# A change to a kernel

A Trainium2 kernel in raw Bass. Each change is traced through the code before it is run; then its result is given, and at the end why.

## The inputs

The reference program's inputs, by name, type and shape:

~~~text
L0_attn_a_x: float32 [8, 256, 128]
L0_attn_a_Wr: float32 [128, 128]
L0_attn_a_Wk: float32 [128, 128]
L0_attn_a_Wv: float32 [128, 128]
L0_attn_a_Wo: float32 [128, 128]
L0_attn_a_decay: float32 [128]
L0_attn_a_ln_w: float32 [128]
L0_attn_b_rotation_params: float32 [16, 8]
L0_attn_b_entangle_params: float32 [16, 8]
L0_ffn_gate_w: float32 [128, 8]
L0_ffn_gate_b: float32 [8]
L0_ffn_w1: float32 [8, 128, 256]
L0_ffn_b1: float32 [8, 256]
L0_ffn_w2: float32 [8, 256, 128]
L0_ffn_b2: float32 [8, 128]
L1_attn_a_time_decay: float32 [16, 1]
L1_attn_a_time_first: float32 [16, 1]
L1_attn_a_time_mix: float32 [1, 1, 128]
L1_attn_a_Wk: float32 [128, 128]
L1_attn_a_Wv: float32 [128, 128]
L1_attn_a_Wr: float32 [128, 128]
L1_attn_a_Wo: float32 [128, 128]
L1_attn_b_A_log: float32 [128, 16]
L1_attn_b_W_xdt: float32 [64, 128]
L1_attn_b_b_xdt: float32 [64]
L1_attn_b_W_dt: float32 [128, 64]
L1_attn_b_b_dt: float32 [128]
L1_attn_b_W_B: float32 [16, 128]
L1_attn_b_b_B: float32 [16]
L1_attn_b_W_C: float32 [16, 128]
L1_attn_b_b_C: float32 [16]
L1_attn_b_D: float32 [128]
L1_ffn_gamma: float32 [128]
L1_ffn_beta: float32 [128]
L1_ffn_w_q: float32 [2048, 128]
L1_ffn_keys: float32 [8, 32, 2, 128]
L1_ffn_key_in: float32 [1024, 128]
L1_ffn_key_out: float32 [1024, 128]
~~~

## The kernel

This version passes the check below. Parts that the changes do not touch are left out, as marked.

~~~python
import concourse.bass as bass
from concourse import mybir
from contextlib import ExitStack
F32 = mybir.dt.float32
F32R = mybir.dt.float32r
BF16 = mybir.dt.bfloat16
F16 = mybir.dt.float16
U32 = mybir.dt.uint32
ALU = mybir.AluOpType
ACT = mybir.ActivationFunctionType
AX = mybir.AxisListType
B, T, D = 8, 256, 128
N = B * T
NT = N // 128
CW = 512
NC = N // CW
BPC = CW // T
HEADS, HD = 16, 8
E, HID, TOPE = 8, 256, 2
HT = HID // 128
NS, DTR = 16, 64
# ... lines 22 to 26 left out
W_STEP, W_ROWS = 32, 96
SPLITS = 7
(V_ROT, V_ENT, V_MIX, V_BDT, V_D, V_GAMMA, V_BETA, V_BXDT, V_BBC) = range(9)
def chunk(c, w=CW):
    return slice(c * w, (c + 1) * w)
# ... lines 32 to 35 left out
class Norm:
    def __init__(self, k, sem, name):
# ... lines 38 to 43 left out
        self.z_ready = sem(name + "_z_ready")
    def pe(self, e):
# ... lines 46 to 53 left out
            e.matmul(k.bank[NC + c % 2][:, :], k.mean[:, :], k.sq[:, c % 2, :],
                     start=True, stop=True).then_inc(self.var_ready, 1)
        centre(0)
        centre(1)
        for c in range(NC):
            var(c)
# ... lines 60 to 66 stand in the diff
            e.wait_ge(self.centred_ready, c + 1)
            if c >= 2:
                e.wait_ge(self.var_ready, c - 1)
            e.activation(k.sq[:, c % 2, :], k.bank[c][:, :], ACT.Square).then_inc(self.square_ready, 1)
        square(0)
        square(1)
        for c in range(NC):
            e.wait_ge(self.var_ready, c + 1)
            e.activation(k.logv[:, c % 2, :], k.bank[NC + c % 2][:, :], ACT.Ln,
                         bias=k.eps_ln[:, 0:1]).then_inc(self.log_ready, 1)
            if c + 2 < NC:
                square(c + 2)
            e.wait_ge(self.log_ready, c + 1)
            if c >= 2:
# ... lines 81 to 86 stand in the diff
        e.tensor_tensor(k.zT[:, chunk(c)], k.bank[c][:, :], k.rstd[:, c % 2, :],
                        ALU.mult).then_inc(self.z_ready, 1)
    def dve(self, e):
        for c in range(NC):
            self.dve_chunk(e, c)
CUT = 12
def high_part(e, dst, src):
    return e.tensor_scalar(dst.bitcast(U32), src.bitcast(U32), CUT, CUT, ALU.logical_shift_right, ALU.logical_shift_left)
def product(e, out, w, x, start=True, stop=True):
    pairs = ((0, 0), (0, 1), (1, 0))
    for i, (a, b) in enumerate(pairs):
# ... lines 98 to 111 left out
    def sem(name):
        sems.append(nc.alloc_semaphore(name=f"{name}_{k.stage}"))
        return sems[-1]
    return ctx, sb, sem
def load_the_rest(e, t, k, raw):
    e.dma_start(raw.w1[:, :, :], t["L0_ffn_w1"].rearrange("e c h -> c e h")).then_inc(raw.experts_loaded, 16)
    e.dma_start(raw.w2[:, :, :], t["L0_ffn_w2"].rearrange("e (s p) c -> p (e s) c", p=128)).then_inc(raw.experts_loaded, 16)
    for j, name in enumerate(("L1_attn_a_Wk", "L1_attn_a_Wv", "L1_attn_a_Wr", "L1_attn_a_Wo")):
# ... lines 120 to 162 left out
def copy_groups(e, engine, k, groups, which, packed, done):
    for g in which:
# ... lines 165 to 169 left out
        if engine == "scalar":
            e.activation(dst, src, ACT.Copy).then_inc(done, 1)
        else:
            e.tensor_copy(dst, src).then_inc(done, 1)
def setup(nc, k, t, raw):
    ctx, sb, sem = phase(nc, k)
    with ctx:
# ... lines 177 to 181 left out
        with nc.Block() as block:
# ... lines 183 to 188 left out
            def _(e):
                for j, name in enumerate(("L0_attn_a_Wr", "L0_attn_a_Wk", "L0_attn_a_Wv", "L0_attn_a_Wo")):
                    e.dma_start(raw.w0[:, j, :], t[name]).then_inc(raw.w0_loaded, 16)
                for r, name in enumerate(("L0_attn_a_decay", "L0_attn_a_ln_w")):
# ... lines 193 to 224 left out
def prepare(nc, k, raw):
    ctx, sb, sem = phase(nc, k)
    with ctx:
# ... lines 228 to 235 left out
        with nc.Block() as block:
            @block.gpsimd
            def _(e):
                e.wait_ge(raw.small_loaded, 16 * 17)
                for r in (32, 64):
                    e.tensor_copy(raw.small[r:r + 1, 3, :].rearrange("o (h d) -> o h d", h=HEADS),
                                  along(raw.by_head[r:r + 1, :], HD)).then_inc(spread, 1)
# ... lines 243 to 261 left out
            def _(e):
                copy_groups(e, "scalar", k, groups, range(1, len(groups), 2), packed, copied_act)
                e.wait_ge(multiplied, 1)
                e.activation(k.M[:, :], k.bank[7][:, :], ACT.Copy).then_inc(copied_act, 1)
            @block.vector
            def _(e):
                copy_groups(e, "vector", k, groups, range(0, len(groups), 2), packed, copied)
                e.wait_ge(copied, 3)
                e.tensor_scalar(k.qscale[:, :], k.vec(V_ROT), k.vec(V_ENT), float(1.0 / HD ** 0.5),
                                ALU.mult, ALU.mult).then_inc(fold, 1)
                e.tensor_scalar(k.one_minus_mix[:, :], k.vec(V_MIX), -1.0, 1.0, ALU.mult, ALU.add).then_inc(fold, 1)
# ... lines 273 to 276 left out
    ctx, sb, sem = phase(nc, k)
# ... lines 278 to 301 left out
def decay_attention(nc, k, t, raw):
    ctx, sb, sem = phase(nc, k)
    with ctx:
        ln = Norm(k, sem, "a0")
        dec = sb("dec", [128, 1])
        keep = sb("keep", [128, CW])
# ... lines 308 to 317 left out
        lg_ready, rs_ready, yn_ready, o_ready, x_done = sem("lg_ready"), sem("rs_ready"), sem("yn_ready"), sem("o_ready"), sem("x_done")
        w_cut, w_split, w2_high, w_turned, w_ready = sem("w_cut"), sem("w_split"), sem("w2_high"), sem("w_turned"), sem("w_ready")
        with nc.Block() as block:
# ... lines 321 to 333 left out
            def _(e):
                ln.pe(e)
# ... lines 336 to 340 left out
                for c in range(NC):
                    e.wait_ge(ln.z_ready, c + 1)
# ... lines 343 to 354 left out
                for c in range(NC):
                    e.wait_ge(yn_ready, c + 1)
                    if c >= 2:
                        e.wait_ge(x_done, c - 1)
# ... lines 359 to 361 left out
            def _(e):
                ln.act(e)
                e.wait_ge(w_ready, 1)
                e.activation(dec[:, :], k.vec0[:, 0:1], ACT.Sigmoid).then_inc(dec_ready, 1)
                for c in range(NC):
                    e.wait_ge(proj, 3 * c + 1)
                    e.activation(ksb[:, chunk(c)], k.bank[5][:, :], ACT.Copy).then_inc(k_ready, 1)
# ... lines 369 to 383 left out
                e.activation(k.w2h[:, :, :, :].rearrange("p e s c -> p (e s) c"), raw.w2cut[:, :, :], ACT.Copy).then_inc(w2_high, 1)
            @block.vector
            def _(e):
                ln.dve(e)
# ... lines 388 to 396 left out
                e.memset(keep[:, :], 1.0).then_inc(prep, 1)
                e.tensor_scalar(dec[:, :], dec[:, :], 1e-7, None, ALU.max).then_inc(prep, 1)
                e.wait_ge(prep, 4)
                e.tensor_scalar(keep[:, :], keep[:, :], dec[:, 0:1], None, ALU.mult).then_inc(prep, 1)
                e.wait_ge(prep, 5)
                e.tensor_tensor_scan(scale[:, :], keep[:, 0:T], first[:, :], 0.0, ALU.mult, ALU.add).then_inc(prep, 1)
                e.wait_ge(prep, 6)
                for b in range(BPC):
                    e.tensor_scalar(clipm[:, b * T:(b + 1) * T], scale[:, :], 1e10, 1.0, ALU.mult, ALU.min).then_inc(prep, 1)
                    e.memset(keep[:, b * T:b * T + 1], 0.0).then_inc(prep, 1)
# ... lines 407 to 411 left out
                for c in range(NC):
# ... lines 413 to 418 left out
                    e.tensor_tensor_scan(state[:, c % 2, :], keep[:, :], kvm[:, c % 2, :], 0.0,
                                         ALU.mult, ALU.add).then_inc(step, 1)
# ... lines 421 to 425 left out
                for c in range(NC + 1):
# ... lines 427 to 431 left out
                    if c >= 1:
                        e.wait_ge(o_ready, c)
                        e.tensor_tensor(k.xT[:, chunk(c - 1)], k.bank[(c - 1) % 2][:, :], k.xT[:, chunk(c - 1)],
                                        ALU.add).then_inc(x_done, 1)
def mixture(nc, k):
    ctx, sb, sem = phase(nc, k)
    with ctx:
        ln = Norm(k, sem, "moe")
# ... lines 440 to 445 left out
        part = sb("part", [128, NT, W_ROWS])
# ... lines 447 to 456 left out
        expert_done, x_done = sem("expert_done"), sem("x_done")
# ... lines 458 to 460 left out
        AHEAD = 3
        W0, GATE, SUM = 4, 6, 6
        def wait(e, s, v):
            if not (isinstance(v, int) and v <= 0):
                e.wait_ge(s, v)
# ... lines 466 to 470 left out
        with nc.Block() as block:
            @block.gpsimd
            def _(e):
                e.memset(part[:, :, :], 0.0).then_inc(zeroed, 1)
# ... lines 475 to 494 left out
            def _(e):
                ln.pe(e)
                for c in range(NC):
                    e.wait_ge(ln.z_ready, c + 1)
# ... lines 499 to 502 left out
                def first(c, x):
                    for s in range(HT):
                        j = x * HT + s
                        wait(e, h_ready, c * JT + (j - 3))
                        if isinstance(c, int) and s == 0:
# ... lines 508 to 515 left out
                def second(c, x):
                    if x == 0:
                        wait(e, x_done, c)
# ... lines 519 to 530 left out
                for x in range(1, AHEAD):
                    first(0, x)
                e.wait_ge(split, SPLITS)
                for c in range(NC):
                    for q in range(4):
                        mm = e.transpose(k.bank[W0 + c][0:W_ROWS, q * 128:(q + 1) * 128], part[:, 4 * c + q, :], k.ident[:, :])
# ... lines 537 to 542 left out
                def body(c):
                    end = isinstance(c, int) and c == NC - 1
                    for x in range(E):
                        if not (end and x + AHEAD >= E):
                            first(c + (x + AHEAD) // E, (x + AHEAD) % E)
# ... lines 548 to 552 left out
            def _(e):
                ln.act(e)
# ... lines 555 to 561 left out
                def round_high(c, x):
                    for s in range(HT):
                        wait(e, high_ready, c * JT + x * HT + s + 1)
                        wait(e, expert_done, c * E + (x - 3))
                        e.activation(hh[:, x % 4, s, :], hcut[:, x % 4, s, :], ACT.Copy).then_inc(hh_ready, 1)
# ... lines 567 to 575 left out
                for c in range(NC):
                    e.wait_ge(turned, c + 1)
                    e.activation(partT16[:, chunk(c)], k.bank[W0 + c][0:W_ROWS, :], ACT.Copy).then_inc(turned_act, 1)
                def body(c):
                    end = isinstance(c, int) and c == NC - 1
                    for x in range(E):
                        round_high(c, x)
                        if not (end and x + AHEAD >= E):
                            relu(c + (x + AHEAD) // E, (x + AHEAD) % E)
                every_chunk(e, body)
            @block.vector
            def _(e):
                for c in range(NC):
                    ln.dve_chunk(e, c)
                    e.wait_ge(ln.z_ready, c + 1)
# ... lines 591 to 601 left out
                e.tensor_reduce(total[:, :], ex[:, :, :], AX.X, ALU.add).then_inc(g, 1)
# ... lines 603 to 620 left out
                e.tensor_tensor(picked[:, :, :], picked[:, :, :], picked2[:, :, :], ALU.add).then_inc(g, 1)
# ... lines 622 to 625 left out
                for s in range(3):
                    dst = part[:, :, s * W_STEP:s * W_STEP + E]
# ... lines 628 to 638 left out
                def add(c):
                    e.wait_ge(expert_done, (c + 1) * E)
                    e.tensor_tensor(k.xT[:, bass.ds(c * CW, CW)], k.bank[SUM][:, :], k.xT[:, bass.ds(c * CW, CW)],
                                    ALU.add).then_inc(x_done, 1)
                def body(c):
                    for x in range(E):
# ... lines 645 to 654 left out
                        if x == 0 and not (isinstance(c, int) and c == 0):
                            add(c - 1)
                every_chunk(e, body)
                add(NC - 1)
PARTS = 3
RUNS_OF_PARTS = ((0, 0, 3), (3, 0, 2), (5, 0, 1)), ((0, 0, 3), (3, 1, 2), (5, 2, 1))
QK_ROWS = 6 * HD
HC = HD + 1
# ... lines 663 to 669 stand in the diff
    for b in range(B):
        step(b, b % 2)
def head_attention(nc, k):
    ctx, sb, sem = phase(nc, k)
    with ctx:
        ln = Norm(k, sem, "hd")
        q = sb("q", [128, 2, CW])
        rest = sb("rest", [128, 2, CW])
        parts = sb("parts", [128, NC, 2, 3, CW], BF16)
        kept = nc.dram_tensor("attention_parts", (2, HEADS, PARTS, HD, N), BF16, kind="Internal").ap()
        slots = sb("slots", [128, SLOTS, 2, HALF, T], BF16)
        V = sb("V", [128, NT, HEADS, HD + 1])
        m = sb("m", [128, 2, HEADS])
        negm, nrest = sb("negm", [HEADS, T]), sb("nrest", [HEADS, T])
        mparts = sb("mparts", [HEADS, 2, MAX_ROWS, T], BF16)
        P = sb("P", [128, 2, 2, 2, T])
        Vh = sb("Vh", [128, 2, 2, HEADS, CB])
        both = sb("both", [128, 2, T])
        recip, o = sb("recip", [128, 2 * HEADS]), sb("o", [128, 2, D])
        q_ready, hi_ready, rest_ready, mid_ready, lo_ready = sem("q_ready"), sem("hi_ready"), sem("rest_ready"), sem("mid_ready"), sem("lo_ready")
# ... lines 690 to 696 stand in the diff
        recip_ready, o_ready, o_turned, x_done = sem("recip_ready"), sem("o_ready"), sem("o_turned"), sem("x_done")
        G1, G2 = 16, 8
        LOADS = 2 * 2 * 3
        MAX_LOADS = 2 * MAX_ROWS
        MAX_GROUPS = (3, 3, 3, 3, 2, 2, 0, 0)
        def wait(e, s, v):
            if not (isinstance(v, int) and v <= 0):
                e.wait_ge(s, v)
# ... lines 705 to 716 stand in the diff
                        for w in range(2):
                            for to, part, n in RUNS_OF_PARTS[w]:
                                e.dma_start(slots[64 * a + to * HD:64 * a + (to + n) * HD, u, w, :, :],
                                            kept[w, HALF * a:HALF * (a + 1), part:part + n, :, b * T:(b + 1) * T]
                                            .rearrange("h s d t -> (s d) h t")).then_inc(slot_loaded[u], 16)
                def maxima(b):
                    u = b % SLOTS
                    e.wait_ge(mparts_ready, b + 1)
                    for a in range(2):
                        for s in range(MAX_ROWS):
# ... lines 727 to 756 stand in the diff
                        e.wait_ge(mid_ready, n + 1)
                        e.tensor_tensor(parts[:, c, w, 2, :], rest[:, n % 2, :], parts[:, c, w, 1, :],
                                        ALU.subtract).then_inc(lo_ready, 1)
# ... lines 760 to 765 stand in the diff
                        for s in range(2):
                            e.tensor_copy(Vh[:, u, j, :, :].rearrange("p (c s) x -> p s c x", s=2)[:, s, :, s * HC:(s + 1) * HC],
                                          V[:, bass.ds(2 * b + j, 1), :, :].rearrange("p a (c s) d -> p s (a c) d", s=2)[:, s, :, :])\
                                .then_inc(vh_ready, 1)
# ... lines 770 to 793 stand in the diff
                    e.activation(both[:, :, :], k.bank[6].rearrange("p (r t) -> p r t", r=2),
                                 ACT.Copy).then_inc(both_ready, 1)
                def step(b, u):
                    for g in range(G2):
                        if g == 1 and not (isinstance(b, int) and b == 0):
                            both_out(b - 1)
                        wait(e, s2_ready, b * G2 + g + 1)
                        wait(e, pv_group, b * G2 + g - 1)
# ... lines 802 to 805 left out
                both_out(B - 1)
            @block.tensor
            def _(e):
                ln.pe(e)
                for c in range(NC):
                    e.wait_ge(ln.z_ready, c + 1)
                    if c >= 2:
                        e.wait_ge(v_ready, c - 1)
# ... lines 814 to 816 left out
                    mm.then_inc(v_turned, 1)
                e.wait_ge(v_ready, NC)
                def scores_for_max(b, n):
                    u, a, m0, i = b % SLOTS, n % 2, 2 * (n // 2 % 4), n // 8
                    if n == 0:
                        e.wait_ge(slot_loaded[u], 16 * LOADS * (b // SLOTS + 1))
                    wait(e, max_ready, b * G1 + n - 1)
                    for x in range(2):
                        mm = e.matmul(k.bank[a][:, x * T:(x + 1) * T],
                                      slots[64 * a:64 * a + QK_ROWS, u, 0, m0 + x, i * 128:(i + 1) * 128],
                                      slots[64 * a:64 * a + QK_ROWS, u, 1, m0 + x, :], start=True, stop=True)
# ... lines 828 to 834 stand in the diff
                def scores(b, g):
                    u = b % SLOTS
                    if g == 0:
                        e.wait_ge(max_loaded[u], 16 * MAX_LOADS * (b // SLOTS + 1))
                    wait(e, p_ready, b * G2 + g - 1)
                    for j in range(2):
                        for a in range(2):
                            rows = slice(64 * a, 64 * a + QK_ROWS + MAX_ROWS)
                            mm = e.matmul(k.psum[:, 2 + 2 * (g % 2) + a, j * T:(j + 1) * T],
                                          slots[rows, u, 1, head(g, a), j * 128:(j + 1) * 128],
                                          slots[rows, u, 0, head(g, a), :], start=True, stop=True)
                    mm.then_inc(s2_ready, 1)
                def values(b, u, g):
                    wait(e, p_ready, b * G2 + g + 1)
# ... lines 849 to 851 left out
                    for j in range(2):
                        for a in range(2):
                            h = head(g, a)
                            c = h // 2
                            mm = e.matmul(k.bank[6][c * CB:(c + 1) * CB, a * T:(a + 1) * T], Vh[:, u, j, HALF * a + h, :],
                                          P[:, g % 2, a, j, :], start=(g % 4 == 0 and j == 0), stop=(g % 4 == 3 and j == 1))
# ... lines 858 to 864 stand in the diff
                            mm = e.transpose(k.bank[7][:, (2 * i + r) * 128:(2 * i + r + 1) * 128],
                                             both[:, r, i * 128:(i + 1) * 128], k.ident[:, :])
                    mm.then_inc(both_turned, 1)
                def turn_out(b):
                    wait(e, o_ready, b + 1)
# ... lines 870 to 914 stand in the diff
                        e.wait_ge(hi_ready, n + 1)
                        if n >= 2:
# ... lines 917 to 922 stand in the diff
                        if g == 0:
                            wait(e, mt_ready, b)
                        h = HALF * (g % 2) + 2 * (g // 2 % 4)
                        e.tensor_reduce(m[:, g // 8, h:h + 2],
                                        k.bank[g % 2].rearrange("p (a t) -> p a t", a=2), AX.X, ALU.max)\
                            .then_inc(max_ready, 1)
                        between(g)
                    e.wait_ge(mt_ready, b + 1)
                    i = 5 * b
                    e.tensor_scalar(negm[:, :], k.bank[7][0:HEADS, 0:T], -1.0, None, ALU.mult).then_inc(mstep, 1)
                    e.wait_ge(mstep, i + 1)
                    if b >= 2:
                        e.wait_ge(max_loaded[(b - 2) % SLOTS], 16 * MAX_LOADS * ((b - 2) // SLOTS + 1))
                    e.tensor_copy(mparts[:, u, 0, :], negm[:, :]).then_inc(mstep, 1)
                    e.wait_ge(mstep, i + 2)
                    e.tensor_tensor(nrest[:, :], negm[:, :], mparts[:, u, 0, :], ALU.subtract).then_inc(mstep, 1)
                    e.wait_ge(mstep, i + 3)
                    e.tensor_copy(mparts[:, u, 1, :], nrest[:, :]).then_inc(mstep, 1)
                    e.wait_ge(mstep, i + 4)
                    e.tensor_tensor(mparts[:, u, 2, :], nrest[:, :], mparts[:, u, 1, :], ALU.subtract).then_inc(mstep, 1)
                    e.wait_ge(mstep, i + 5)
                    e.sem_inc(mparts_ready, 1)
                def normalise(b):
                    e.wait_ge(both_turned, b + 1)
                    out = k.bank[7].rearrange("p (a x) -> p a x", x=CB)[:, :, 0:2 * HC].rearrange("p a (s d) -> p a s d", d=HC)
                    e.reciprocal(recip[:, :].rearrange("p (a s) -> p a s", s=2), out[:, :, :, HD]).then_inc(recip_ready, 1)
                    e.wait_ge(recip_ready, b + 1)
                    wait(e, o_turned, b)
                    e.tensor_tensor(o[:, :, :].rearrange("p i (h s d) -> p (i h) s d", s=2, d=HD), out[:, :, :, 0:HD],
                                    along(recip[:, :].rearrange("p (a s) -> p a s", s=2), HD), ALU.mult).then_inc(o_ready, 1)
                def add(b):
# ... lines 954 to 968 stand in the diff
def time_mix_attention(nc, k):
    ctx, sb, sem = phase(nc, k)
    with ctx:
        ln = Norm(k, sem, "a1")
        mixed, xm = sb("mixed", [128, 2, CW]), sb("xm", [128, 2, CW])
        w = sb("w", [128, 1])
        now = sb("now", [128, 1])
        keep = sb("keep", [128, CW])
# ... lines 977 to 982 left out
        w1_ready, w_ready, prep, step, kv_ready, y_ready, o_ready, x_done = sem("w1_ready"), sem("w_ready"), sem("prep"), sem("step"), sem("kv_ready"), sem("y_ready"), sem("o_ready"), sem("x_done")
# ... lines 984 to 988 left out
        with nc.Block() as block:
            @block.gpsimd
            def _(e):
                e.memset(floor[:, :], 1e-16).then_inc(floor_set, 1)
                for c in range(NC):
# ... lines 994 to 999 left out
                    e.tensor_tensor(o[:, :, 1:T], a[:, :, 1:T], p[:, :, 0:T - 1], ALU.add).then_inc(den_ready, 1)
# ... lines 1001 to 1005 left out
            def _(e):
                ln.pe(e)
                def out(c):
                    e.wait_ge(y_ready, c + 1)
                    if c >= 1:
                        e.wait_ge(x_done, c)
# ... lines 1012 to 1023 left out
            def _(e):
                ln.act(e)
# ... lines 1026 to 1030 left out
                def mixed_in(c):
                    e.wait_ge(ln.z_ready, c + 1)
                    if c >= 2:
                        e.wait_ge(mix_ready, 2 * (c - 1))
                    e.activation(mixed[:, c % 2, :], k.zT[:, chunk(c)], ACT.Copy, scale=k.vec(V_MIX)).then_inc(mixed_ready, 1)
# ... lines 1036 to 1062 left out
            def _(e):
                ln.dve(e)
                e.wait_ge(w_ready, 1)
                e.memset(keep[:, :], 1.0).then_inc(prep, 1)
                e.wait_ge(prep, 1)
                e.tensor_scalar(keep[:, :], keep[:, :], w[:, 0:1], None, ALU.mult).then_inc(prep, 1)
                e.wait_ge(prep, 2)
                for b in range(BPC):
                    e.memset(keep[:, b * T:b * T + 1], 0.0).then_inc(prep, 1)
                e.wait_ge(prep, 2 + BPC)
                def mix(c):
# ... lines 1074 to 1078 left out
                    e.scalar_tensor_tensor(out=o[:, :, 1:T], in0=z[:, :, 0:T - 1], scalar=k.one_minus_mix[:, 0:1],
                                           in1=a[:, :, 1:T], op0=ALU.mult, op1=ALU.add).then_inc(mix_ready, 1)
                    e.wait_ge(mix_ready, 2 * c + 2)
                    e.sem_inc(xm_ready, 1)
                def add(c):
                    e.wait_ge(o_ready, c + 1)
                    e.tensor_tensor(k.xT[:, chunk(c)], k.bank[7][:, :], k.xT[:, chunk(c)], ALU.add).then_inc(x_done, 1)
                mix(0)
                for c in range(NC):
# ... lines 1088 to 1097 left out
                    e.tensor_tensor_scan(past_k[:, u, :], keep[:, :], ek[:, u, :], 0.0, ALU.mult, ALU.add).then_inc(step, 1)
                    if c:
                        add(c - 1)
                    e.wait_ge(kv_ready, c + 1)
                    e.tensor_tensor_scan(past_kv[:, u, :], keep[:, :], kv[:, u, :], 0.0, ALU.mult, ALU.add).then_inc(step, 1)
# ... lines 1103 to 1107 left out
                    e.scalar_tensor_tensor(out=o[:, :, 1:T], in0=a[:, :, 1:T], scalar=now[:, 0:1],
                                           in1=p[:, :, 0:T - 1], op0=ALU.mult, op1=ALU.add).then_inc(step, 1)
# ... lines 1110 to 1114 left out
                add(NC - 1)
def state_space(nc, k):
    ctx, sb, sem = phase(nc, k)
    with ctx:
        ln = Norm(k, sem, "ss")
# ... lines 1120 to 1124 left out
        parts = sb("parts", [6 * NS, N], BF16)
# ... lines 1126 to 1130 left out
        xdt_mm, xdt_ready, dt_mm, bc_mm, v_ready, neg_ready = sem("xdt_mm"), sem("xdt_ready"), sem("dt_mm"), sem("bc_mm"), sem("v_ready"), sem("neg_ready")
        ex_ready, log_ready, dt_ready, dtu_ready = sem("ex_ready"), sem("log_ready"), sem("dt_ready"), sem("dtu_ready")
        bc_ready, hi_ready, rest_ready, mid_ready, parts_ready = sem("bc_ready"), sem("hi_ready"), sem("rest_ready"), sem("mid_ready"), sem("parts_ready")
        b_mm, c_mm, bs_ready, ab_ready, bu_ready = sem("b_mm"), sem("c_mm"), sem("bs_ready"), sem("ab_ready"), sem("bu_ready")
        h_ready, hc_ready, y_mm, zd_ready, x_done, a_now_ready = sem("h_ready"), sem("hc_ready"), sem("y_mm"), sem("zd_ready"), sem("x_done"), sem("a_now_ready")
        pick_ready, mid_moved, restart = sem("pick_ready"), sem("mid_moved"), sem("restart")
        def wait(e, s, v):
            if not (isinstance(v, int) and v <= 0):
                e.wait_ge(s, v)
# ... lines 1140 to 1149 left out
        with nc.Block() as block:
            @block.gpsimd
            def _(e):
# ... lines 1153 to 1161 left out
                for c in range(NC):
                    u = c % 2
                    e.wait_ge(mid_ready, c + 1)
                    e.tensor_tensor(parts[4 * NS:6 * NS, chunk(c)], bc_rest[:, u, :], bc_mid[:, u, :], ALU.subtract).then_inc(parts_ready, 1)
# ... lines 1166 to 1174 left out
            def _(e):
                ln.pe(e)
                def project(c):
                    e.wait_ge(ln.z_ready, NC if c == 0 else c + 1)
# ... lines 1179 to 1184 left out
                for c in range(NC):
# ... lines 1186 to 1188 left out
                    if c >= 2:
                        e.wait_ge(v_ready, c - 1)
# ... lines 1191 to 1193 left out
                e.wait_ge(v_ready, NC)
# ... lines 1195 to 1197 left out
                def spread_b(n, c):
                    wait(e, bs_ready, n * NC + c - 1)
                    n, c = n + c // NC, c % NC
                    e.matmul(k.bank[c % 2][:, :], row_of(n), parts[:, chunk(c)], start=True, stop=True).then_inc(b_mm, 1)
                def spread_c(n, c):
                    wait(e, hc_ready, n * NC + c - 1)
                    n, c = n + c // NC, c % NC
                    e.matmul(k.bank[2 + c % 2][:, :], row_of(n + NS), parts[:, chunk(c)], start=True, stop=True).then_inc(c_mm, 1)
                def state(n, s):
                    end = isinstance(n, int) and n == NS - 1
                    for c in range(NC):
# ... lines 1209 to 1213 left out
                        e.matmul(k.bank[4 + c][:, :], k.ident[:, :], hc[:, c, :], start=isinstance(n, int) and n == 0,
# ... lines 1215 to 1222 left out
            def _(e):
                ln.act(e)
                e.activation(k.A[:, :], k.A[:, :], ACT.Exp).then_inc(A_step, 1)
                e.wait_ge(set_up, 1)
                def rows_in(c):
# ... lines 1228 to 1233 left out
                    if c >= 2:
                        e.wait_ge(rest_ready, c - 1)
                    e.activation(bc[:, u, :], k.bank[4 + u][0:2 * NS, :], ACT.Identity, bias=k.vec(V_BBC)[0:2 * NS, :]).then_inc(bc_ready, 1)
                    e.wait_ge(bc_ready, c + 1)
                    e.activation(parts[0:2 * NS, chunk(c)], bc[:, u, :], ACT.Copy).then_inc(hi_ready, 1)
                def softplus(c):
                    u = c % 2
                    e.wait_ge(rest_ready, c + 1)
# ... lines 1242 to 1244 left out
                    e.activation(bc_mid[:, u, :], bc_rest[:, u, :], ACT.Copy).then_inc(mid_ready, 1)
# ... lines 1246 to 1256 left out
                def state(n, s):
                    wait(e, a_now_ready, n + 1)
                    for c in range(NC):
# ... lines 1260 to 1262 left out
                        e.activation(Bs[:, c, :], k.bank[c % 2][:, :], ACT.Copy).then_inc(bs_ready, 1)
# ... lines 1264 to 1268 left out
            def _(e):
                e.wait_ge(picked, 4)
                e.tensor_copy(pick[:, :, :], along(one_of[:, :], 128)).then_inc(pick_ready, 1)
                ln.dve(e)
                e.wait_ge(A_step, 1)
                e.tensor_scalar(k.A[:, :], k.A[:, :], -1.0, None, ALU.mult).then_inc(A_step, 1)
                def steps_in(c):
                    u = c % 2
                    e.wait_ge(hi_ready, c + 1)
                    if c >= 2:
                        e.wait_ge(parts_ready, c - 1)
                    e.tensor_tensor(bc_rest[:, u, :], bc[:, u, :], parts[0:2 * NS, chunk(c)], ALU.subtract).then_inc(rest_ready, 1)
                    e.wait_ge(dt_mm, c + 1)
                    e.tensor_scalar(v[:, u, :], k.bank[2 + u][:, :], k.vec(V_BDT), None, ALU.add).then_inc(v_ready, 1)
                    e.wait_ge(v_ready, c + 1)
                    e.scalar_tensor_tensor(out=neg[:, u, :], in0=v[:, u, :], scalar=-1.0, in1=v[:, u, :],
                                           op0=ALU.mult, op1=ALU.min).then_inc(neg_ready, 1)
                def steps_out(c):
                    u = c % 2
                    e.wait_ge(mid_ready, c + 1)
                    e.tensor_copy(parts[2 * NS:4 * NS, chunk(c)], bc_mid[:, u, :]).then_inc(mid_moved, 1)
                    e.wait_ge(log_ready, c + 1)
                    e.scalar_tensor_tensor(out=dt[:, chunk(c)], in0=v[:, u, :], scalar=0.0, in1=neg[:, u, :],
                                           op0=ALU.max, op1=ALU.add).then_inc(dt_ready, 1)
# ... lines 1293 to 1302 left out
                def state(n, s):
                    if not (isinstance(n, int) and n == NS - 1):
                        column(n + 1, 1 - s)
                    for c in range(NC):
# ... lines 1307 to 1310 left out
                        e.tensor_tensor_scan(h[:, c, :], Ab[:, c, :], Bu[:, c, :], 0.0, ALU.mult, ALU.add).then_inc(h_ready, 1)
# ... lines 1312 to 1318 left out
                for c in range(NC):
                    e.scalar_tensor_tensor(out=k.zT[:, chunk(c)], in0=k.zT[:, chunk(c)], scalar=k.vec(V_D),
                                           in1=k.xT[:, chunk(c)], op0=ALU.mult, op1=ALU.add).then_inc(zd_ready, 1)
                for c in range(NC):
                    e.wait_ge(zd_ready, c + 1)
                    e.wait_ge(y_mm, (NS - 1) * NC + c + 1)
                    e.tensor_tensor(k.xT[:, chunk(c)], k.bank[4 + c][:, :], k.zT[:, chunk(c)], ALU.add).then_inc(x_done, 1)
# ... lines 1326 to 1335 left out
def product_keys(nc, k):
    ctx, sb, sem = phase(nc, k)
    with ctx:
        ln = Norm(k, sem, "pk")
# ... lines 1340 to 1367 left out
        rows_ready, oh_ready, outer_mm, wg_ready, out_mm, x_done, settled, folded = sem("rows_ready"), sem("oh_ready"), sem("outer_mm"), sem("wg_ready"), sem("out_mm"), sem("x_done"), sem("settled"), sem("folded")
        high_out, joined = sem("high_out"), sem("joined")
        def wait(e, s, v):
            if not (isinstance(v, int) and v <= 0):
                e.wait_ge(s, v)
# ... lines 1373 to 1384 left out
        with nc.Block() as block:
            @block.tensor
            def _(e):
# ... lines 1388 to 1423 left out
                def out(p):
                    wait(e, wg_ready, 2 * p + 2)
                    wait(e, x_done, p)
# ... lines 1427 to 1429 left out
                e.wait_ge(ln.z_ready, NC)
# ... lines 1431 to 1444 left out
            def _(e):
# ... lines 1446 to 1451 left out
                def sims_out(p):
                    wait(e, topi_ready, p)
                    for t in range(2):
                        wait(e, a_mm, sim_use(p) + t + 1)
                        e.activation(sims[:, t, :], k.bank[A0 + t][:, :], ACT.Copy).then_inc(a_used, 1)
# ... lines 1457 to 1462 left out
                def numbers(p):
                    wait(e, topi_ready, p + 1)
                    wait(e, cand_key_ready, p)
                    e.activation(topf[:, 0, :, :], topi[:, 0, :, :], ACT.Copy, scale=float(NK)).then_inc(topf_ready, 1)
                    e.activation(topf[:, 1, :, :], topi[:, 1, :, :], ACT.Copy).then_inc(topf_ready, 1)
                def positions(p):
                    wait(e, pos_ready, p + 1)
                    wait(e, hit_ready, p)
                    e.activation(posf[:, :, :].rearrange("p b a -> p a b"), pos[:, :, :], ACT.Copy).then_inc(posf_ready, 1)
# ... lines 1472 to 1475 left out
                def parts_out(p):
                    wait(e, split_i_ready, p + 1)
                    wait(e, turned, p)
                    e.activation(split[:, :, :], split_i[:, :, :], ACT.Copy).then_inc(split_ready, 1)
# ... lines 1480 to 1482 left out
                    e.activation(shareT[:, 0, :], k.bank[TB][:, 256:384], ACT.Copy).then_inc(turned_out_part, 1)
                    e.activation(highT[:, :], k.bank[TB][:, 128:256], ACT.Copy).then_inc(turned_out_part, 1)
                    e.activation(lowT[:, :], k.bank[TB][:, 0:128], ACT.Copy).then_inc(turned_out, 1)
                def highs_out(p, a):
                    for q in range(2):
# ... lines 1488 to 1490 left out
                        e.activation(high_part_of[:, q, :, :, :],
                                     k.psum[:, O0 + 2 * q:O0 + 2 * q + 2, :].rearrange("p b (n s t j) -> p s t j (b n)", s=2, t=2, j=HI)[:, 0],
                                     ACT.Copy).then_inc(high_out, 1)
                sims_out(0)
                e.activation(low_no[:, :, :], along(k.iota_f[:, :], OW), ACT.Copy).then_inc(low_made, 1)
# ... lines 1496 to 1552 left out
            def _(e):
                for c in range(NC):
                    ln.dve_chunk(e, c)
                    e.wait_ge(ln.z_ready, c + 1)
# ... lines 1557 to 1565 left out
                e.tensor_scalar(bn_bias[:, :], bn_bias[:, :], k.vec(V_BETA), None, ALU.add).then_inc(bn, 1)
                e.wait_ge(bn, 5)
                def normalise(p):
                    wait(e, a_mm, sim_use(p - 1) + 2 if not (isinstance(p, int) and p == 0) else 0)
                    e.tensor_scalar(xn[:, :], k.zT[:, bass.ds(p * PW, PW)], bn_scale[:, 0:1], bn_bias[:, 0:1],
                                    ALU.mult, ALU.add).then_inc(xn_ready, 1)
# ... lines 1572 to 1606 left out
                def pick(p):
# ... lines 1608 to 1616 left out
                    while left > 2:
                        half = left // 2
                        e.tensor_tensor(hit[:, 0:half, :, :], hit[:, 0:half, :, :], hit[:, left - half:left, :, :], ALU.add).then_inc(folded, 1)
# ... lines 1620 to 1622 left out
                def experts(p):
                    wait(e, folded, FOLDS * (p + 1))
                    e.tensor_tensor(expert_i[:, :].rearrange("p (h k) -> p k h", k=TOPK), hit[:, 0, :, :], hit[:, 1, :, :],
                                    ALU.add).then_inc(expert_i_ready, 1)
# ... lines 1627 to 1631 left out
                    e.tensor_reduce(total[:, :], ex[:, :, :], AX.X, ALU.add).then_inc(total_ready, 1)
# ... lines 1633 to 1657 left out
                def join(p, a):
                    if a == 0:
                        wait(e, out_mm, p)
                    for q in range(2):
                        n = QUARTERS * p + 2 * a + q
                        wait(e, high_out, n + 1)
                        e.tensor_tensor(weights(a)[:, :, :, q * QW:(q + 1) * QW],
                                        k.psum[:, O0 + 2 * q:O0 + 2 * q + 2, :].rearrange("p b (n s t j) -> p s t j (b n)", s=2, t=2, j=HI)[:, 1],
                                        high_part_of[:, q, :, :, :], ALU.add).then_inc(joined, 1)
# ... lines 1667 to 1672 left out
                def add(p):
                    wait(e, out_mm, p + 1)
                    e.tensor_tensor(k.xT[:, bass.ds(p * PW, PW)], k.bank[XB][:, 0:PW], k.xT[:, bass.ds(p * PW, PW)],
                                    ALU.add).then_inc(x_done, 1)
# ... lines 1677 to 1720 left out
        k.bank = [k.psum[:, i, :] for i in range(8)]
# ... lines 1722 to 1774 left out
~~~

## The check

Each version is built for the chip and then run in the instruction-level simulator with its race detector on. The run must end, and the outputs must be finite and agree with the reference within bounds. A version can fail by a data race, a semaphore race, a deadlock, NaN or inf, wrong values, a read of memory that it has not written, or a refusal by the build. The simulator fills memory that was never written with NaN and refuses most reads of bytes that still belong to an earlier tile.

## Change 1, to the kernel above

~~~diff
--- before.py
+++ after.py
@@ -60,7 +60,7 @@
             if c + 2 < NC:
                 centre(c + 2)
         e.wait_ge(self.log_ready, NC)
-    def act(self, e):
+    def act(self, e, after=lambda c: None):
         k = self.k
         e.preload_act_table_set("natural_log_exp_and_others")
         def square(c):
@@ -81,6 +81,7 @@
                 e.wait_ge(self.z_ready, c - 1)
             e.activation(k.rstd[:, c % 2, :], k.logv[:, c % 2, :], ACT.Exp,
                          scale=-0.5).then_inc(self.rstd_ready, 1)
+            after(c)
     def dve_chunk(self, e, c):
         k = self.k
         e.wait_ge(self.rstd_ready, c + 1)
@@ -663,7 +664,9 @@
 COLS, CB = 4, 32
 MAX_ROWS = 3
 HALF = HEADS // 2
-SLOTS = 3
+SLOTS = 4
+AHEAD = 2
+ONE_PAIR = 1.0 + 0x3F80 / 2 ** 23
 def head(g, a):
     return g ^ (2 * a)
 def per_batch(e, step):
@@ -690,7 +693,7 @@
         parts_kept = [sem(f"parts_kept{c}") for c in range(NC)]
         slot_loaded = [sem(f"slot_loaded{u}") for u in range(SLOTS)]
         max_loaded = [sem(f"max_loaded{u}") for u in range(SLOTS)]
-        v_turned, v_ready, ones_set = sem("v_turned"), sem("v_ready"), sem("ones_set")
+        v_turned, v_ready, ones_set, v_ones = sem("v_turned"), sem("v_ready"), sem("ones_set"), sem("v_ones")
         s1_ready, max_ready, mt_ready, mstep, mparts_ready = sem("s1_ready"), sem("max_ready"), sem("mt_ready"), sem("mstep"), sem("mparts_ready")
         s2_ready, p_ready, pv_group = sem("s2_ready"), sem("p_ready"), sem("pv_group")
         vh_zero, vh_ready, both_ready, both_turned = sem("vh_zero"), sem("vh_ready"), sem("both_ready"), sem("both_turned")
@@ -705,12 +708,12 @@
         with nc.Block() as block:
             @block.sync
             def _(e):
-                def keep(c):
-                    e.wait_ge(lo_ready, 2 * (c + 1))
-                    for w in range(2):
-                        for part in range(PARTS):
-                            e.dma_start(kept[w, :, part if w == 0 else PARTS - 1 - part, :, chunk(c)],
-                                        parts[:, c, w, part, :]).then_inc(parts_kept[c], 16)
+                def keep_first():
+                    for part, ready in enumerate((hi_ready, mid_ready, lo_ready)):
+                        e.wait_ge(ready, 2)
+                        for w in range(2):
+                            e.dma_start(kept[w, :, part if w == 0 else PARTS - 1 - part, :, chunk(0)],
+                                        parts[:, 0, w, part, :]).then_inc(parts_kept[0], 16)
                 def load(b):
                     u = b % SLOTS
                     for a in range(2):
@@ -727,30 +730,29 @@
                             r = 64 * a + QK_ROWS + s
                             e.dma_start(slots[r:r + 1, u, 0, :, :],
                                         mparts[HALF * a:HALF * (a + 1), b % 2, s, :]).then_inc(max_loaded[u], 16)
-                keep(0)
+                keep_first()
                 e.wait_ge(ones_set, 2)
                 e.wait_ge(parts_kept[0], 16 * 2 * PARTS)
                 load(0)
-                keep(1)
                 load(1)
-                keep(2)
                 e.wait_ge(parts_kept[1], 16 * 2 * PARTS)
                 load(2)
-                keep(3)
                 maxima(0)
+                maxima(1)
+                load(3)
                 for c in range(2, NC):
                     e.wait_ge(parts_kept[c], 16 * 2 * PARTS)
-                for b in range(B - 1):
-                    maxima(b + 1)
-                    if b + SLOTS < B:
-                        e.wait_ge(s2_ready, (b + 1) * G2)
-                        load(b + SLOTS)
+                for b in range(B - AHEAD):
+                    if b + SLOTS <= B and b:
+                        e.wait_ge(s2_ready, b * G2)
+                        load(b + SLOTS - 1)
+                    maxima(b + AHEAD)
             @block.gpsimd
             def _(e):
-                for a in range(2):
-                    e.memset(slots[64 * a + 32:64 * a + 64, :, 1, :, :], 1.0).then_inc(ones_set, 1)
-                e.wait_ge(ones_set, 2)
-                e.memset(V[:, :, :, :], 1.0).then_inc(ones_set, 1)
+                e.memset(V[:, :, :, HD:HD + 1], 1.0).then_inc(v_ones, 1)
+                e.wait_ge(v_ones, 1)
+                e.memset(slots[32:64, :, 1, :, :].bitcast(F32), ONE_PAIR).then_inc(ones_set, 1)
+                e.wait_ge(ones_set, 1)
                 for c in range(NC):
                     for w in range(2):
                         n = 2 * c + w
@@ -760,6 +762,7 @@
                 e.memset(Vh[:, :, :, :, :], 0.0).then_inc(vh_zero, 1)
                 e.wait_ge(vh_zero, 1)
                 e.wait_ge(v_ready, NC)
+                e.wait_ge(v_ones, 1)
                 def step(b, u):
                     wait(e, pv_group, (b - 1) * G2)
                     for j in range(2):
@@ -770,24 +773,42 @@
                 per_batch(e, step)
             @block.scalar
             def _(e):
-                ln.act(e)
                 def high(n):
                     c, w = n // 2, n % 2
                     src = q[:, c % 2, :] if w == 0 else k.zT[:, chunk(c)]
                     e.wait_ge(q_ready, c + 1)
                     e.activation(parts[:, c, w, 0, :], src, ACT.Copy).then_inc(hi_ready, 1)
-                high(0)
-                for c in range(NC):
+                def mid(n):
+                    e.wait_ge(rest_ready, n + 1)
+                    e.activation(parts[:, n // 2, n % 2, 1, :], rest[:, n % 2, :], ACT.Copy).then_inc(mid_ready, 1)
+                def values_out(c):
+                    e.wait_ge(v_turned, c + 1)
+                    e.activation(V[:, 4 * c:4 * c + 4, :, 0:HD].rearrange("p t h d -> p (t h) d"),
+                                 k.bank[4 + c % 2].rearrange("p (a d) -> p a d", d=HD), ACT.Copy).then_inc(v_ready, 1)
+                def keep(c):
+                    e.wait_ge(lo_ready, 2 * (c + 1))
                     for w in range(2):
-                        n = 2 * c + w
+                        for part in range(PARTS):
+                            e.dma_start(kept[w, :, part if w == 0 else PARTS - 1 - part, :, chunk(c)],
+                                        parts[:, c, w, part, :]).then_inc(parts_kept[c], 16)
+                def first_chunk(c):
+                    if c == 1:
+                        high(0)
+                        high(1)
+                    if c == 2:
+                        mid(0)
+                        mid(1)
+                ln.act(e, first_chunk)
+                high(2)
+                values_out(0)
+                for c in range(1, NC):
+                    for n in (2 * c, 2 * c + 1):
                         if n + 1 < 2 * NC:
                             high(n + 1)
-                        e.wait_ge(rest_ready, n + 1)
-                        e.activation(parts[:, c, w, 1, :], rest[:, n % 2, :], ACT.Copy).then_inc(mid_ready, 1)
-                    e.wait_ge(v_turned, c + 1)
-                    e.wait_ge(ones_set, 3)
-                    e.activation(V[:, 4 * c:4 * c + 4, :, 0:HD].rearrange("p t h d -> p (t h) d"),
-                                 k.bank[4 + c % 2].rearrange("p (a d) -> p a d", d=HD), ACT.Copy).then_inc(v_ready, 1)
+                        mid(n)
+                    values_out(c)
+                for c in range(1, NC):
+                    keep(c)
                 def both_out(b):
                     e.wait_ge(pv_group, (b + 1) * G2)
                     wait(e, both_turned, b)
@@ -828,7 +849,7 @@
                     mm.then_inc(s1_ready, 1)
                 def turn_max(b):
                     wait(e, max_ready, (b + 1) * G1)
-                    wait(e, x_done, b - 1)
+                    wait(e, x_done, b - AHEAD)
                     for s in range(2):
                         mm = e.transpose(k.bank[7][0:HEADS, s * 128:(s + 1) * 128], m[:, s, :], k.ident[:, :])
                     mm.then_inc(mt_ready, 1)
@@ -858,7 +879,7 @@
                     mm.then_inc(pv_group, 1)
                 def turn_both(b):
                     wait(e, both_ready, b + 1)
-                    wait(e, mstep, (b + 1) * 5 + 1 if not (isinstance(b, int) and b + 1 >= B) else B * 5)
+                    wait(e, mstep, min((b + AHEAD) * 5 + 1, B * 5))
                     wait(e, x_done, b)
                     for i in range(2):
                         for r in range(2):
@@ -870,45 +891,43 @@
                     for i in range(2):
                         mm = e.transpose(k.bank[7][:, i * 128:(i + 1) * 128], o[:, i, :], k.ident[:, :])
                     mm.then_inc(o_turned, 1)
-                for g in range(G1):
-                    scores_for_max(0, g)
-                turn_max(0)
+                for b in range(AHEAD):
+                    for g in range(G1):
+                        scores_for_max(b, g)
+                    turn_max(b)
                 def step(b, u):
-                    ahead = not (isinstance(b, int) and b + 1 >= B)
+                    ahead = b + AHEAD < B
                     for g in range(G2):
                         groups = range(sum(MAX_GROUPS[:g]), sum(MAX_GROUPS[:g + 1])) if ahead else ()
                         for n in groups[:1]:
-                            scores_for_max(b + 1, n)
+                            scores_for_max(b + AHEAD, n)
                         scores(b, g)
                         for n in groups[1:2]:
-                            scores_for_max(b + 1, n)
+                            scores_for_max(b + AHEAD, n)
                         if g:
                             values(b, u, g - 1)
                         for n in groups[2:]:
-                            scores_for_max(b + 1, n)
+                            scores_for_max(b + AHEAD, n)
                         if not (isinstance(b, int) and b == 0):
                             if g == 2:
                                 turn_both(b - 1)
                             if g == 4:
                                 turn_out(b - 1)
-                        if g == 5 and ahead:
-                            turn_max(b + 1)
+                        if g == 6 and ahead:
+                            turn_max(b + AHEAD)
                     values(b, u, G2 - 1)
                 per_batch(e, step)
                 turn_both(B - 1)
                 turn_out(B - 1)
             @block.vector
             def _(e):
-                ln.dve(e)
+                e.memset(slots[96:128, :, 1, :, :].bitcast(F32), ONE_PAIR).then_inc(ones_set, 1)
                 def queries(c):
                     if c >= 2:
                         e.wait_ge(rest_ready, 2 * (c - 2) + 1)
                         e.wait_ge(hi_ready, 2 * (c - 2) + 1)
                     e.tensor_scalar(q[:, c % 2, :], k.zT[:, chunk(c)], k.qscale[:, 0:1], None, ALU.mult).then_inc(q_ready, 1)
-                queries(0)
-                for c in range(NC):
-                    if c + 1 < NC:
-                        queries(c + 1)
+                def rests(c):
                     for w in range(2):
                         n = 2 * c + w
                         e.wait_ge(q_ready, c + 1)
@@ -917,6 +936,17 @@
                             e.wait_ge(lo_ready, n - 1)
                         src = q[:, c % 2, :] if w == 0 else k.zT[:, chunk(c)]
                         e.tensor_tensor(rest[:, n % 2, :], src, parts[:, c, w, 0, :], ALU.subtract).then_inc(rest_ready, 1)
+                for c in range(2):
+                    ln.dve_chunk(e, c)
+                    e.wait_ge(ln.z_ready, c + 1)
+                    queries(c)
+                rests(0)
+                for c in range(2, NC):
+                    ln.dve_chunk(e, c)
+                    e.wait_ge(ln.z_ready, c + 1)
+                    queries(c)
+                    rests(c - 1)
+                rests(NC - 1)
                 def maxima(b, u, between):
                     for g in range(G1):
                         e.wait_ge(s1_ready, b * G1 + g + 1)
@@ -954,15 +984,19 @@
                     e.wait_ge(o_turned, b + 1)
                     e.tensor_tensor(k.xT[:, bass.ds(b * T, T)], k.bank[7][:, 0:T], k.xT[:, bass.ds(b * T, T)],
                                     ALU.add).then_inc(x_done, 1)
-                maxima(0, 0, lambda g: None)
+                def out_in(b, g):
+                    if b >= 0 and g == 8:
+                        normalise(b)
+                    if b >= 0 and g == 12:
+                        add(b)
+                for b in range(AHEAD):
+                    maxima(b, b % 2, lambda g: None)
                 def step(b, u):
-                    if isinstance(b, int) and b == 0:
-                        maxima(1, 1, lambda g: None)
-                    elif isinstance(b, int) and b == B - 1:
+                    if b + AHEAD < B:
+                        maxima(b + AHEAD, u, lambda g: out_in(b - 1, g))
+                    else:
                         normalise(b - 1)
                         add(b - 1)
-                    else:
-                        maxima(b + 1, 1 - u, lambda g: normalise(b - 1) if g == 8 else add(b - 1) if g == 13 else None)
                 per_batch(e, step)
                 normalise(B - 1)
                 add(B - 1)
~~~

### Trace

1. The diff in order, without judgement.
 - `Norm.act` gains `after`, called after each Exp.
 - `SLOTS` goes 3 to 4, with `AHEAD = 2`, `ONE_PAIR` and semaphore `v_ones` new.
 - Sync: `keep_first` writes chunk 0 part by part; the load and maxima order shifts; the other `keep`s leave.
 - Pool: `V` memset covers only column `HD`; `slots[32:64]` is set through an F32 view; `ones_set` is incremented once here.
 - Scalar: `high`/`mid` move into the norm; `keep(1..3)` is issued here.
 - Tensor: maxima run two batches ahead; `turn_max` and `turn_both` waits change, and `turn_max` moves to g=6.
 - Vector: `slots[96:128]` memset with an `ones_set` increment; norm interleaved with `queries`/`rests`; `add` at g=12.

2. Can the callback stall the norm? ACT issues Exp(0), Exp(1), `high(0)`, `high(1)`, Exp(2), `mid(0)`, `mid(1)`, Exp(3), `high(2)`. `high(0)` needs q_ready 1, which DVE gives after `dve_chunk(0)`. `mid(1)` needs rest_ready 2; `rests(0)` sits before `dve_chunk(2)` and needs hi_ready 2, issued before Exp(2). `square(3)` was issued in trip 1. `rests(1)` needs hi_ready 3 and 4; `high(3)` stands behind `values_out(0)`, which needs v_turned 1, and PE gets there after log_ready 4 and z_ready 1. `rests(2)` needs `high(4)`, which needs q_ready 3 from before it. No cycle appears.

3. Are `q` and `rest` overwritten early? `queries(2)` waits rest_ready 1 and hi_ready 1, the two readers of slot 0. `rests` at n=2 waits lo_ready 1, and lo itself follows mid. For `zT`, `high(1)` waits q_ready 1, and DVE passed `e.wait_ge(ln.z_ready, c + 1)` before that increment. These close.

4. Does the ones constant hold? 0x3F80/2^23 is an exact fp32 fraction, so `ONE_PAIR` has bits 0x3F803F80, two bf16 ones. The last dimension, 256 bf16, becomes 128 words. Rows 48 to 50 and 112 to 114 with w=1 lie in 32..63 and 96..127. SBUF memsets are legal on both engines. How the builder treats `bitcast` of this strided slice is not printed. The growth is one slot, 2·8·256·2 = 8192 bytes per partition; the total cannot be formed.

5. Who orders the `ones_set` readers? The increments are Pool's `e.memset(slots[32:64, ...]).then_inc(ones_set, 1)` and DVE's `e.memset(slots[96:128, ...]).then_inc(ones_set, 1)`. Sync's `e.wait_ge(ones_set, 2)` needs both, so loads follow both writes. Pool, however, has `e.wait_ge(ones_set, 1)` straight after its own memset. DVE's memset is the first DVE instruction of the block and waits for nothing; Pool's waits only on `v_ones`, Pool's own. So the value 1 can come from DVE while Pool's memset still runs, or from Pool. The architecture page of the Trainium skill states that engines run in parallel and meet only through semaphores, so nothing picks between them. In the earlier version both increments came from Pool and its wait was for 2, the full count. Here the wait is for a partial count from two unordered engines.

6. Does that wait protect bytes? Pool goes on to lo subtraction, which touches `rest` and `parts`, not `slots`. No data conflict follows, but the wait itself can be met by different increments. No other line orders DVE's increment against Pool's wait.

7. `V`: Pool writes only column 8, ACT columns 0 to 7, so the bytes are disjoint. The `Vh` copy waits `v_ready` NC and `v_ones` 1. This closes.

8. Slots by hand: `load(0)` to `load(3)` fill 0..3. At sync b=1, `s2_ready` 8 means scores(0) are done, and `load(4)` rewrites slot 0. At b=4, s2_ready 32 frees slot 3 for `load(7)`. `maxima(6)` writes slot 2 at b=4, after scores(2); `maxima(7)` at b=5 writes slot 3, after the wait for 32. `load(3)` reads chunk 1, waited for through `parts_kept[1]`, all of whose increments come from `keep(1)` on ACT. Chunks 2 and 3 are waited for before `load(4)`. `mparts[b % 2]` reuse waits `max_loaded[(b-2) % 4]`.

9. Bank 7: `turn_max(1)` waits max_ready 32; DVE reads bank 7 for batch 0 and waits mstep before starting maxima(1). `turn_max(2)` in step 0 likewise follows the negm read of batch 1. `turn_both(0)` waits mstep 11, the negm read of batch 2. `turn_both(5)` waits 36, that of batch 7; `turn_both(6)` waits 40. `turn_max(b+2)` waits x_done b, given by `add(b-1)`. Reads and writes alternate as needed.

10. Is there a cycle at g=12? In PE step b, n=13 needs twelve maxima of that batch, g 0..11, and DVE's `add` comes only after the twelfth-index reduce, so n=13 is issued and `turn_out` follows. `normalise` at DVE g=8 waits `turn_both` at PE g=2, which follows n=8; n=8 needs seven maxima. Last steps 6 and 7 take the `else` branch: `normalise(b-1)`, `add(b-1)`. No deadlock found.

11. Weighing: data order, slots, banks and progress close on printed waits. The one place that stays open is Pool's `e.wait_ge(ones_set, 1)` of step 5, reachable early in the phase on every schedule, since the two increments are unordered by construction. The check counts a wait that different increments can meet as a failure, though the wait guards no bytes. The forecast is a semaphore race on `ones_set`.

Verdict before the run: it fails with a semaphore race (chance of passing: 17 in 100).

### Result

The version failed with a semaphore race.

~~~text
SemaphoreRace: Pool (I-2597) waits for semaphore $125 ones_set_4 >= 1, which can be met by DVE (I-4161) (incremented it to 1) and also by Pool (I-2595) (incremented it to 2): on hardware the wait may pass after either.
~~~

## Trying a fix

Step 5 found it: I-2597 is Pool's `e.wait_ge(ones_set, 1)`, I-4161 likely DVE's memset (to 1), I-2595 Pool's (to 2). Per step 6 the wait guards no bytes Pool uses, so it goes; Sync's wait for 2 counts both. No other printed wait has this slip.

~~~diff
--- before.py
+++ after.py
@@ -753,5 +753,4 @@
                 e.wait_ge(v_ones, 1)
                 e.memset(slots[32:64, :, 1, :, :].bitcast(F32), ONE_PAIR).then_inc(ones_set, 1)
-                e.wait_ge(ones_set, 1)
                 for c in range(NC):
                     for w in range(2):
~~~

Only Sync's `e.wait_ge(ones_set, 2)` is left in print, and it needs both increments, so either order satisfies it the same way and the loads still follow both memsets. Pool's next work touches `rest`, `parts`, `V` and `Vh`, not `slots`. No count or space changes. The remaining risk is a second fault in the larger reordering or in left-out lines; the slot, bank and semaphore counts recounted from print close. Chance of passing: 86 in 100.

The patched version failed with a data race.

~~~text
RaceCondition: Serialization hazard (Pool instruction with Q7 core 0 writing SBUF partitions 32-47 then Pool instruction with Q7 core 2 writing SBUF partitions 32-47): the earlier instruction is Pool instruction #95 and engine Pool is only synchronized with Pool instructions through #94 when the current instruction issues; two Q7 cores both reading, or both writing, the same 16 SBUF partitions at the same time can corrupt data and hang the Pool engine (seen on trn2 hardware). Make the Pool engine wait for the earlier instruction's completion before it issues the current one.
Earlier instruction:
I-2595 :  PL Memset wait:S[v_ones_4]>=1 out=[dt.float32@slots_4_set+263168:[[8192, 32], [2048, 4], [1, 1024]]] mode=Const constant=1065369472  update:S[ones_set_4]++1
Current instruction:
[cut]
~~~

### A second try, on top of the first

The semaphore race is gone, but the first cause was half wrong: it judged the removed wait by bytes alone. The message's #95 is I-2595, Pool's memset of `slots[32:64]`. Cores are counted from the operand's start partition, so core 0 writes partitions 32 to 47 there. An instruction that starts at partition 0 gives those partitions to core 2. The current instruction is cut; it is likely the first lo subtraction, which writes `parts` over 128 partitions. Pool is synchronized only through #94, likely the `v_ones` wait, so the two cores may write together. Pool needs a wait that certainly includes its own memset. `e.wait_ge(ones_set, 1)` did not, since DVE could meet it; the count 2 needs both increments, as Sync's wait does.

~~~diff
--- before.py
+++ after.py
@@ -753,4 +753,5 @@
                 e.wait_ge(v_ones, 1)
                 e.memset(slots[32:64, :, 1, :, :].bitcast(F32), ONE_PAIR).then_inc(ones_set, 1)
+                e.wait_ge(ones_set, 2)
                 for c in range(NC):
                     for w in range(2):
~~~

Both increments of `ones_set` are needed for 2, so only one state meets the wait, and Pool's memset has completed before the lo loop starts. DVE's memset is its block's first instruction and waits for nothing printed, so no cycle arises. Space and other counts stay. The earlier `v_ones` wait already separates the `V` memset from this one. A later fault in the reordered phase remains possible. Chance of passing: 88 in 100.

The patched version passed the check.

The run confirms that a wait for both increments ends the semaphore race and the core hazard; the patched version was not run on a chip. It cures both. Pool now also waits for Vector's memset, but the first lo waits for `mid_ready` in any case, which follows Vector work behind that memset. The second try's "#94, likely the `v_ones` wait" is wrong: I-2595 itself prints that wait; #94 is likely the `V` memset.

## Why change 1 failed

A wait for at least a count is safe against an increment that it did not count if that increment is ordered after the wait or after the increments counted. On `ones_set`, Pool's and Vector's increments were ordered in neither way, so the check's complaint was sound. In the passing kernel both increments before Pool's wait came from Pool, the wait was for 2, and the third followed it.

The first try showed that the wait also had work to do. The second rule is that two Pool instructions in which different Q7 cores both read, or both write, the same 16 SBUF partitions need a wait for the earlier one's completion or an explicit drain between them, even where their bytes are disjoint. The GPSIMD page of the Trainium skill states that program order alone does not hold the cores together. With the wait for 1, Vector's increment could let Pool go on while its own memset ran, so more than the checker's bookkeeping was at stake: the hazard is real on trn2.

The trace in hindsight. Step 5 decided the result: it set Pool's wait against one increment from Pool and one from DVE.

Step 5 has one false phrase: for the earlier version it says "its wait was for 2, the full count". The earlier total was 3, because the `V` memset also incremented `ones_set` and scalar waited for 3; 2 covered the two `slots` memsets, and the third was issued after the wait.

Step 6 rightly found no shared bytes behind the wait, but its "No data conflict follows" went too far, and step 11 leaned on it: the wait also had to keep two Q7 cores off the same partitions, as the first try's run showed.

In step 9 the counts 11, 36 and 40 for `turn_both` hold, and in step 8 the count 32 for `load(7)`. The pass of the patched version settles, for the check, the `bitcast` and space doubts of step 4, as those lines remain.

To carry over. When a change moves one of several increments of a semaphore to another engine, recheck every wait on it below the full count: if an increment that the wait does not count is ordered neither after the wait nor after the increments that it counts, the check can report a semaphore race even where the wait guards no bytes. Before removing such a wait on Pool, check also whether it is what keeps two Q7 cores from both reading, or both writing, the same 16 partitions at once.
